# A change to a kernel

A Trainium2 kernel in Tile. Each change is traced through the code before it is run; then its result is given, and at the end why.

## The inputs

From the reference program:

~~~python
kernel_name = 'mk_perceiver_d1_seqx_r2_7e8c6c'
~~~

The reference program's inputs, by name, type and shape:

~~~text
x: float32 [4, 128, 1024]
ctx_2048: float32 [4, 2048, 1024]
L0_xattn_Wq: float32 [1024, 1024]
L0_xattn_bq: float32 [1024]
L0_xattn_Wkv: float32 [1024, 2048]
L0_xattn_bkv: float32 [2048]
L0_xattn_Wp: float32 [1024, 1024]
L0_xattn_bp: float32 [1024]
L0_attn_Wq: float32 [1024, 1024]
L0_attn_bq: float32 [1024]
L0_attn_Wk: float32 [1024, 1024]
L0_attn_bk: float32 [1024]
L0_attn_Wv: float32 [1024, 1024]
L0_attn_bv: float32 [1024]
L0_attn_Wo: float32 [1024, 1024]
L0_attn_bo: float32 [1024]
L0_ffn_gate_up_packed: int32 [5632, 128]
L0_ffn_gate_up_scales: float16 [8, 5632]
L0_ffn_down_packed: int32 [1024, 352]
L0_ffn_down_scales: float16 [22, 1024]
~~~

## The kernel

This version passes the check below. Parts that the changes do not touch are left out, as marked.

~~~python
import math
from contextlib import ExitStack
import numpy as np
import concourse.bass as bass
import concourse.tile as tile
from concourse import bass_isa, mybir
from concourse._compat import with_exitstack
from concourse.bass import ts
from concourse.masks import make_causal_mask, make_identity
F32 = mybir.dt.float32
BF16 = mybir.dt.bfloat16
F16 = mybir.dt.float16
I32 = mybir.dt.int32
I16 = mybir.dt.int16
F32R = mybir.dt.float32r
AF = mybir.ActivationFunctionType
ALU = mybir.AluOpType
AX = mybir.AxisListType
PSUM = bass.MemoryType.PSUM
DRAM = bass.MemoryType.DRAM
P = 128
B, S, C = 4, 128, 1024
NT = B * S // P
NC = C // P
H, D = 16, 64
NP = H // 2
NK = 4 * 2048
KB = NK // 512
KT = NK // P
KC = 2048
NKC = NK // KC
SC = 1024
NSC = NK // SC
NEC = 2
EC = NK // NEC
LAG_T = NSC + 4
LAG_V = NSC + 7
COPIES_DVE = (0, 4)
INNER = 2816
WORDS = INNER // 8
NI = INNER // P
WHOLE = 2
REST = (NI - 8 * WHOLE) // 2
ROUND = 12582912.0
LOWEST = -3.0e38
F16_UNITS = 16777216.0
UP = 4096.0
# ... lines 48 to 50 left out
def tile_perceiver(
    ctx: ExitStack,
    tc: tile.TileContext,
    x,
    ctxT,
    xWq,
    xbq,
    xWkv,
    xbkv,
    xWp,
    xbp,
# ... lines 62 to 76 left out
):
    nc = tc.nc
    const = ctx.enter_context(tc.tile_pool(name="const", bufs=1))
    dram = ctx.enter_context(tc.tile_pool(name="dram", bufs=1, space=DRAM))
    ident = const.tile([P, P], F32, name="ident")
    make_identity(nc, ident)
    k_d = [dram.tile([H, 2, D, KC // 2], BF16, name=f"k_d{c}") for c in range(NKC)]
    sk_d = [dram.tile([H, KC], F32, name=f"sk_d{c}") for c in range(NKC)]
    v_d = dram.tile([NK, C], F32, name="v_d")
    sv_d = dram.tile([1, C], F32, name="sv_d")
    vq_d = dram.tile([NP, P, KT, P], F16, name="vq_d")
    gu_d = dram.tile([2 * NI, P, NC, P], F32, name="gu_d")
    dn_d = dram.tile([2, NI // 2, P, 2, 512], F32, name="dn_d")
    def load_row(pool, row, n, name):
        t = pool.tile([P, n], F32, name=name)
        nc.sync.dma_start(out=t, in_=row.partition_broadcast(P))
        return t
    def transpose_into(psum, dst, src, columns, scale=1.0):
        for g in range(2):
            pt = psum.tile([P, 4, P], F32, name="pt", tag="pt", bufs=2)
            for i in range(4):
                nc.tensor.transpose(pt[:, i, :], columns(src, 4 * g + i), ident)
            nc.scalar.mul(dst[:, 4 * g : 4 * g + 4, :], pt, scale)
    def chunk(src, k):
        return src[:, ts(k, P)]
    def layernorm(pool, xt, xn):
        st = pool.tile([P, 2, nc.vector.BN_STATS_DIM], F32, name="ln_st", tag="ln_st", bufs=2)
        for i in range(2):
            nc.vector.bn_stats(st[:, i, :], xt[:, ts(i, 512)])
        mv = pool.tile([P, 2], F32, name="ln_mv", tag="ln_mv", bufs=2)
        nc.vector.bn_aggr(mv, st)
        rstd = pool.tile([P, 1], F32, name="ln_rstd", tag="ln_rstd", bufs=2)
        nc.vector.tensor_scalar_add(rstd, mv[:, 1:2], 1e-5)
        nc.scalar.activation(rstd, rstd, AF.Sqrt)
        nc.vector.reciprocal(rstd, rstd)
        nc.vector.tensor_scalar(xn, xt, mv[:, 0:1], rstd, ALU.subtract, ALU.mult)
    def matmul_chunks(ps, lhs, rhs):
        for k in range(NC):
            nc.tensor.matmul(ps, lhsT=lhs(k), rhs=rhs(k), start=(k == 0), stop=(k == NC - 1))
    def split(src, hi, lo, df):
        split_hi(src, hi)
        split_lo(src, hi, lo, df)
    def split_hi(src, hi):
        nc.scalar.mul(hi, src, 1.0 - 0.5 / UP)
    def split_lo(src, hi, lo, df):
        nc.vector.tensor_tensor(lo, src, hi, ALU.subtract)
        nc.vector.scalar_tensor_tensor(df, lo, -1.0 - UP, src, ALU.mult, ALU.add)
    def matmul_halves(a, b, lhs, rhs):
        for k in range(NC):
            for i, ps in enumerate((a, a, b)):
                nc.tensor.matmul(
                    ps,
                    lhsT=lhs(i, k),
                    rhs=rhs(i, k),
                    start=(k == 0 and i != 1),
                    stop=(k == NC - 1 and i != 0),
                )
    def heads(t):
        return t.rearrange("p (h d) -> p h d", d=D)
    def quantise(pool, val, n, s_out, out_b, pre=1.0):
        am = pool.tile([P, n], F32, name="am", tag="am", bufs=2)
        nc.vector.tensor_reduce(am, heads(val), AX.X, ALU.max, apply_absolute_value=True)
        if pre != 1.0:
            nc.vector.tensor_scalar_mul(am, am, pre)
        nc.vector.tensor_scalar(s_out, am, 1.0 / 127.0, 1e-8, ALU.mult, ALU.max)
        rs = pool.tile([P, n], F32, name="rs", tag="rs", bufs=2)
        nc.vector.reciprocal(rs, s_out)
        if pre != 1.0:
            nc.vector.tensor_scalar_mul(rs, rs, pre)
        sc = pool.tile([P, n * D], F32, name="qsc", tag="qsc", bufs=1)
        nc.vector.tensor_tensor(
            heads(sc), heads(val), rs.unsqueeze(2).to_broadcast([P, n, D]), ALU.mult
        )
        nc.vector.tensor_scalar(out_b, sc, ROUND, ROUND, ALU.add, ALU.subtract)
    xq = ExitStack()
    qpool = xq.enter_context(tc.tile_pool(name="qpool", bufs=1, side="right"))
    qT = qpool.tile([P, H, NT * P], BF16, name="qT")
    sq = qpool.tile([P, NT, H], F32, name="sq")
    nsq = qpool.tile([P, NT, H], F32, name="nsq")
    kvstack = ExitStack()
    kv_w = kvstack.enter_context(tc.tile_pool(name="kv_w", bufs=1))
    ident_b = kv_w.tile([P, P], BF16, name="ident_b")
    make_identity(nc, ident_b)
    sk = kv_w.tile([P, NKC, H, KC // P], F32, name="sk")
    vmax = kv_w.tile([P, C], F32, name="vmax", tag="vmax")
    nc.vector.memset(vmax, 0.0)
    w_src = xWkv.rearrange("(k p) n -> p k n", p=P)
    def load_halves(i):
        w3 = []
        for k in range(NC):
            raw = kv_w.tile([P, C], F32, name="w_raw", tag="w_raw", bufs=2)
            nc.sync.dma_start(out=raw, in_=w_src[:, k, ts(i, C)])
            parts = [
                kv_w.tile([P, C], F32R, name=f"w_{n}", tag=f"w_{n}", bufs=NC) for n in "hld"
            ]
            split(raw, *parts)
            nc.scalar.mul(parts[1], parts[1], UP)
            w3.append(parts)
        bias = kv_w.tile([P, C], F32, name="bkv", tag="bkv")
        nc.sync.dma_start(out=bias, in_=xbkv[ts(i, C)].partition_broadcast(P))
        return w3, bias
    with tc.tile_pool(name="q_w", bufs=1) as q_w, tc.tile_pool(
        name="q_ps", bufs=2, space=PSUM
    ) as q_ps:
        xts = []
        for t in range(NT):
            xt = q_w.tile([P, C], F32, name=f"xt{t}", tag="xt", bufs=2)
            nc.sync.dma_start(out=xt, in_=x[ts(t, P), :])
            xts.append(xt)
        wq_src = xWq.rearrange("(k p) n -> p k n", p=P)
        wqs = {}
        for n in range(2):
            for k in range(NC):
                wqs[n, k] = q_w.tile([P, 512], F32, name=f"wq{n}_{k}", tag="wq", bufs=NC + 1)
                nc.sync.dma_start(out=wqs[n, k], in_=wq_src[:, k, ts(n, 512)])
        bq = load_row(q_w, xbq, C, "bq")
        halves = load_halves(1)
        xnTs = []
        for t in range(NT):
            xn = q_w.tile([P, C], F32, name=f"xn{t}", tag="xn", bufs=1)
            layernorm(q_w, xts[t], xn)
            xnT = q_w.tile([P, NC, P], F32, name=f"xnT{t}")
            transpose_into(q_ps, xnT, xn, chunk)
            xnTs.append(xnT)
        for n in range(2):
            for t in range(NT):
                ps = q_ps.tile([P, 512], F32, name="q_ps_t", tag="ps")
                matmul_chunks(ps, lambda k: xnTs[t][:, k, :], lambda k: wqs[n, k])
                qf = q_w.tile([P, 512], F32, name="qf", tag="qf", bufs=2)
                nc.vector.tensor_tensor(qf, ps, bq[:, ts(n, 512)], ALU.add)
                qi = q_w.tile([P, 512], BF16, name="qi", tag="qi", bufs=2)
                quantise(q_w, qf, 8, sq[:, t, ts(n, 8)], qi, pre=1.0 / math.sqrt(D))
                pt = q_ps.tile([P, 4, P], BF16, name="q_pt", tag="ptb")
                for p in range(4):
                    nc.tensor.transpose(pt[:, p, :], qi[:, ts(p, P)], ident_b)
                for j in range(2):
                    rows = slice(D * j, D * j + D)
                    nc.scalar.copy(qT[rows, 8 * n + j : 8 * n + 8 : 2, ts(t, P)], pt[rows])
        nc.vector.tensor_scalar_mul(nsq, sq, -1.0)
        nc.scalar.dma_start(out=qT[D:P, 0:H:2, :], in_=qT[0:D, 0:H:2, :])
        nc.scalar.dma_start(out=qT[0:D, 1:H:2, :], in_=qT[D:P, 1:H:2, :])
    kv_c = kvstack.enter_context(tc.tile_pool(name="kv_c", bufs=2))
    kv_t = kvstack.enter_context(tc.tile_pool(name="kv_t", bufs=2))
    kv_ps = kvstack.enter_context(tc.tile_pool(name="kv_ps", bufs=6, space=PSUM))
    tokens = {}
    def load_tokens(s):
        if s < 2 * KT:
            raw = kv_c.tile([P, NC, P], F32, name="c_raw", tag="c_raw")
            nc.sync.dma_start(out=raw, in_=ctxT[s % KT])
            c3 = [kv_c.tile([P, NC, P], F32R, name=f"c_{n}", tag=f"c_{n}") for n in "hld"]
            split(raw, *c3)
            tokens[s] = c3
    def project_tile(s, halves):
        w3, bias = halves
        load_tokens(s + 1)
        c3 = tokens.pop(s)
        f = kv_t.tile([P, C], F32, name="f", tag="f", bufs=2)
        for n in range(2):
            cols = ts(n, 512)
            a = kv_ps.tile([P, 512], F32, name="kv_a", tag="ps")
            b = kv_ps.tile([P, 512], F32, name="kv_b", tag="ps")
            matmul_halves(a, b, lambda i, k: c3[i][:, k, :], lambda i, k: w3[k][i][:, cols])
            fa = kv_t.tile([P, 512], F32, name="fa", tag="fa")
            nc.scalar.mul(fa, a, 1.0 + 1.0 / UP)
            nc.vector.scalar_tensor_tensor(f[:, cols], b, -1.0 / UP, fa, ALU.mult, ALU.add)
        nc.vector.tensor_tensor(f, f, bias, ALU.add)
        return f
    shifts = kv_w.tile([P, 2], I32, name="shifts")
    nc.sync.dma_start(out=shifts, in_=nibbles)
    def load_words(src, rows, cols, g_src, g0):
        words = kv_t.tile([P, 512], I32, name="words", tag="ki")
        scales = kv_t.tile([P, 512], F16, name="scales", tag="scales")
        n = rows.stop - rows.start
        for at in range(0, P, n):
            nc.sync.dma_start(out=words[at : at + n, :], in_=src[rows, cols])
        for g in range(8):
            nc.sync.dma_start(
                out=scales[ts(g, 16), :],
                in_=g_src[g0 + g % (n // 16), cols].partition_broadcast(16),
            )
        return words, scales
    def expand(words, scales, by, n, dst):
        bits = kv_t.tile([P, C], I32, name="bits", tag="vl")
        b3 = bits.rearrange("p (i n) -> p i n", n=n)
        for i, shift in enumerate(by):
            nc.vector.tensor_scalar(
                b3[:, i, :], words, shift, 3, ALU.logical_shift_left, ALU.arith_shift_right
            )
        nc.vector.tensor_scalar(bits, bits, FP4_BITS, None, ALU.bitwise_and)
        w = kv_w.tile([P, C], F32, name="w_ffn", tag="w_raw", bufs=2)
        nc.vector.tensor_tensor(
            w.rearrange("p (i n) -> p i n", n=n),
            b3.bitcast(F16).rearrange("p i (n two) -> p i n two", two=2)[:, :, :, 1],
            scales.unsqueeze(1).to_broadcast([P, len(by), n]),
            ALU.mult,
        )
        nc.gpsimd.dma_start(out=dst, in_=w.rearrange("p (i n) -> p i n", n=n))
    def ffn_weights():
        for u in range(2 * NI):
            if u % 4 == 0:
                words, scales = load_words(gu_packed, slice(0, P), ts(u // 4, 512), gu_scales, 0)
            cols = ts(u % 4, P)
            by = [28 - 4 * i for i in range(8)]
            yield expand(words[:, cols], scales[:, cols], by, P, gu_d[u])
        for n in range(2):
            cols = ts(n, 512)
            for i in range(WHOLE):
                words, scales = load_words(dn_packed, slice(P * i, P * i + P), cols, dn_scales, 8 * i)
                for k in range(0, 8, 2):
                    by = [28 - 4 * k, 24 - 4 * k]
                    yield expand(words, scales, by, 512, dn_d[n, 4 * i + k // 2])
            for q in range(REST):
                w0 = P * WHOLE + 32 * q
                words, scales = load_words(
                    dn_packed, slice(w0, w0 + 32), cols, dn_scales, 8 * WHOLE + 2 * q
                )
                by = [shifts[:, i : i + 1] for i in range(2)]
                yield expand(words, scales, by, 512, dn_d[n, 4 * WHOLE + q])
    load_tokens(0)
    steps = ffn_weights()
    for tt in range(KT):
        f = project_tile(tt, halves)
        for _ in range(2 if tt in (KT // 3, 2 * KT // 3) else 1):
            next(steps, None)
        va = kv_t.tile([P, C], F32, name="va", tag="qsc", bufs=1)
        nc.scalar.activation(va, f, AF.Abs)
        nc.vector.tensor_tensor(vmax, vmax, va, ALU.max)
        nc.gpsimd.dma_start(out=v_d[ts(tt, P), :], in_=f)
    halves = load_halves(0)
    vall = kv_t.tile([P, C], F32, name="vall", tag="qsc", bufs=1)
    nc.gpsimd.partition_all_reduce(vall, vmax, P, bass_isa.ReduceOp.max)
    nc.vector.tensor_scalar(vall, vall, 1.0 / 127.0, 1e-8, ALU.mult, ALU.max)
    rsv = kv_w.tile([P, C], F32, name="rsv", tag="vmax")
    nc.vector.reciprocal(rsv, vall)
    nc.gpsimd.dma_start(out=sv_d, in_=vall[0:1, :])
    vls = {}
    def load_v(tt):
        if tt < KT:
            vls[tt] = kv_t.tile([P, C], F32, name="vl", tag="vl", bufs=2)
            nc.gpsimd.dma_start(out=vls[tt], in_=v_d[ts(tt, P), :])
    def quantise_v(tt):
        if tt % 2 == 0:
            vls["q"] = kv_t.tile([P, NP, 2, P], F16, name="vq", tag="vq", bufs=1)
        vl, vq = vls.pop(tt), vls["q"]
        nc.vector.tensor_tensor(vl, vl, rsv, ALU.mult)
        nc.vector.tensor_scalar(
            vq[:, :, tt % 2, :],
            vl.rearrange("n (p d) -> n p d", d=P),
            ROUND,
            ROUND,
            ALU.add,
            ALU.subtract,
        )
        load_v(tt + 2)
        if tt % 2 == 1:
            nc.gpsimd.dma_start(
                out=vq_d[:, :, tt - 1 : tt + 1, :].rearrange("p n i d -> n p (i d)"),
                in_=vq.rearrange("n p i d -> n p (i d)"),
            )
    def key_scales(c):
        row = kv_t.tile([P, P, 2], F32, name="sk_row", tag="sk_row", bufs=1)
        for e in range(2):
            pt = kv_ps.tile([P, P], F32, name="sk_pt", tag="ps")
            nc.tensor.transpose(
                pt, sk[:, c].rearrange("p h (i e) -> p e h i", e=2)[:, e], ident
            )
            nc.scalar.copy(row[:, :, e], pt)
        nc.gpsimd.dma_start(
            out=sk_d[c].rearrange("h (i n) -> (h i) n", n=2 * P), in_=row.rearrange("p n e -> p (n e)")
        )
    load_v(0)
    load_v(1)
    for tt in range(KT):
        f = project_tile(KT + tt, halves)
        if tt % 2 == 0:
            kst = kv_t.tile([P, NP, 256], BF16, name="kst", tag="kst", bufs=1)
        ki = kv_t.tile([P, C], BF16, name="ki", tag="ki")
        tiles = KC // P
        c, at_tile = divmod(tt, tiles)
        quantise(kv_t, f, H, sk[:, c, :, at_tile], ki)
        pt = kv_ps.tile([P, NP, P], BF16, name="kv_pt", tag="ptb", bufs=2)
        for p in range(NP):
            nc.tensor.transpose(pt[:, p, :], ki[:, ts(p, P)], ident_b)
        nc.scalar.copy(kst.rearrange("p h (n e) -> p h n e", e=2)[:, :, :, tt % 2], pt)
        quantise_v(tt)
        if tt % 2 == 1:
            group, block = divmod(at_tile // 2, SC // 256)
            half, at_block = divmod(block, SC // 512)
            at_key = 512 * group + 256 * at_block
            for j in range(2):
                nc.gpsimd.dma_start(
                    out=k_d[c][j:H:2, half, :, at_key : at_key + 256].rearrange("p d n -> d p n"),
                    in_=kst[D * j : D * j + D],
                )
        if at_tile == 2 and c > 0:
            key_scales(c - 1)
    key_scales(NKC - 1)
    kvstack.close()
    opool_s = ExitStack()
    opool = opool_s.enter_context(tc.tile_pool(name="opool", bufs=1))
    xo = [opool.tile([P, NT, 512], F32, name=f"xo{n}", tag=f"x{n}") for n in range(2)]
    both = opool.tile([P, 2, C], F32, name="sv_bp", tag="x2")
    sv, bp = both[:, 0, :], both[:, 1, :]
    nc.sync.dma_start(out=sv, in_=sv_d[0].partition_broadcast(P))
    nc.sync.dma_start(out=bp, in_=xbp.partition_broadcast(P))
    with tc.tile_pool(name="at", bufs=2) as at, tc.tile_pool(
        name="at_s", bufs=4
    ) as small, tc.tile_pool(name="sc_ps", bufs=2, space=PSUM) as sc_ps, tc.tile_pool(
        name="at_ps", bufs=3, space=PSUM
    ) as at_ps:
        kts, vqs, sks = {}, {}, {}
        def load_keys(h, c):
            kt = at.tile([P, KC // 2], BF16, name=f"kt{h}_{c}", tag="kt", bufs=5)
            nc.sync.dma_start(out=kt, in_=k_d[c][h].rearrange("f d n -> (f d) n"))
            kts[h, c] = kt
        def load_values(p):
            vq = at.tile([P, KT, P], F16, name=f"vq{p}", tag="vq")
            for c in range(NKC):
                part = ts(c, KT // NKC)
                nc.gpsimd.dma_start(out=vq[:, part, :], in_=vq_d[p, :, part, :])
            vqs[p] = vq
        def load_scales(h, g):
            t = at.tile([P, SC], F32, name=f"sk{h}_{g}", tag="sk", bufs=9)
            c, half = divmod(g, 2)
            nc.sync.dma_start(out=t, in_=sk_d[c][h, ts(half, SC)].partition_broadcast(P))
            sks[h, g] = t
        units = [(h, t) for h in range(H) for t in range(NT)]
        state, avs, sums = {}, {}, {}
        def scores(n, g):
            h, t = units[n]
            if g == 0:
                mx = small.tile([P, NSC], F32, name="mx", tag="mx")
                state[n] = {"mx": mx, "e": [], "a": []}
            if g % (NSC // NEC) == 0:
                e = at.tile([P, EC], F32, name="e", tag="e", bufs=3)
                state[n]["e"].append(e)
            ps = sc_ps.tile([P, SC], F32, name="sc", tag="sc")
# ... lines 414 to 432 left out
        def maximum(n):
            h, t = units[n]
            st = state[n]
            m = st["m"] = small.tile([P, 1], F32, name="m", tag="m")
            nc.vector.tensor_reduce(m, st["mx"], AX.X, ALU.max)
            nc.vector.tensor_scalar(
                m, m, nsq[:, t, h : h + 1], math.log(255.0), ALU.mult, ALU.add
            )
            if t == 0:
                sums[h] = small.tile([P, NT, NEC], F32, name="sum", tag="sum")
        def exponentials(n, c):
            h, t = units[n]
            st = state[n]
            a = at.tile([P, EC], I16, name="a", tag="a", bufs=3)
# ... lines 447 to 455 left out
        def transposes(n, g):
            a = state[n]["a"][g // (NSC // NEC)].bitcast(F32)
            at_word = SC // 2 * (g % (NSC // NEC))
            pt = at_ps.tile([P, SC // 256, P], F32, name="a_pt", tag="a_pt")
            for i in range(SC // 256):
                nc.tensor.transpose(
                    pt[:, i, :], a[:, at_word + P * i : at_word + P * i + P], ident
                )
            aT = at.tile([P, SC // 256, P], I32, name="aT", tag="aT", bufs=6)
            copy = nc.vector.tensor_copy if g in COPIES_DVE else nc.scalar.copy
            copy(aT, pt.bitcast(I32))
            state[n]["aT", g] = aT
        def values(n, g):
            h, t = units[n]
            p, j = divmod(h, 2)
            if t == 0 and g == 0:
                avs[h] = at_ps.tile([P, NT, D], F32, name="av", tag="av", bufs=1)
# ... lines 473 to 485 left out
            if t == NT - 1:
                r = small.tile([P, NT], F32, name="r", tag="r")
# ... lines 488 to 507 left out
        def at_step(s):
            return divmod(s, NSC) if 0 <= s < n_steps else None
# ... lines 510 to 531 left out
    xpool = ctx.enter_context(tc.tile_pool(name="xpool", bufs=1, side="right"))
    x1 = xpool.tile([P, NT, C], F32, name="x1")
    sa_s = ExitStack()
    x3_s = ExitStack()
    x3pool = x3_s.enter_context(tc.tile_pool(name="x3pool", bufs=1, side="right"))
    x3 = [x3pool.tile([P, NT, NC, P], F32R, name=f"x3_{c}") for c in "hld"]
    sa = sa_s.enter_context(tc.tile_pool(name="sa", bufs=1))
    sa_d = sa_s.enter_context(tc.tile_pool(name="sa_d", bufs=6))
    sa_f = sa_s.enter_context(tc.tile_pool(name="sa_f", bufs=1))
    sa_w = sa_s.enter_context(tc.tile_pool(name="sa_w", bufs=6))
    sa_ps = sa_s.enter_context(tc.tile_pool(name="sa_ps", bufs=2, space=PSUM))
    agenda = []
    def do(step, fn, *args):
        agenda.append((step, len(agenda), fn, args))
    PARTS = [(xWp, 0), (xWp, 1), (aWv, 0), (aWq, 0), (aWk, 0), (aWq, 1), (aWk, 1), (aWv, 1)]
    PARTS += [(aWo, 0), (aWo, 1)]
    GROUP = NC
    PART = NT * GROUP
# ... lines 550 to 554 left out
    def load_first(k):
        tag = "qT" if k < 4 else ("kT" if k < 6 else "aT")
        w = sa_f.tile([P, 512], F32, name=f"wp0_{k}", tag=tag, bufs=4 if k < 4 else 2)
        nc.sync.dma_start(out=w, in_=w_src2[0][:, k, :])
        w_first[k] = w
    def load_x(t):
        nc.sync.dma_start(out=x1[:, t, :], in_=x[ts(t, P), :])
    def load_bias(b, n):
        row = sa.tile([P, 512], F32, name="row", tag="row", bufs=3)
        nc.sync.dma_start(out=row, in_=b[ts(n, 512)].partition_broadcast(P))
        return row
    def load_pair(h, kp):
        raw = sa_f.tile([P, 2, 512], F32, name="w_raw", tag="w_raw", bufs=2)
        nc.sync.dma_start(out=raw, in_=w_src2[h][:, 2 * kp : 2 * kp + 2, :])
        live["raw", h, kp] = raw
    def split_pair_hi(h, kp):
        w3s[h, kp] = [
            pool.tile([P, 2, 512], F32R, name=f"sw_{c}", tag=f"sw_{c}")
            for pool, c in ((sa_w, "h"), (sa_w, "l"), (sa_d, "d"))
        ]
        split_hi(live["raw", h, kp], w3s[h, kp][0])
    def split_pair(h, kp):
        split_lo(live.pop(("raw", h, kp)), *w3s[h, kp])
    def add_row(t, n, row):
        nc.gpsimd.tensor_tensor(x1[:, t, ts(n, 512)], x1[:, t, ts(n, 512)], row, ALU.add)
    def first_transposes(t):
        xoT = sa.tile([P, NC, P], F32, name="xoT", tag="sc", bufs=3)
        for g in range(2):
            pt = sa_ps.tile([P, 4, P], F32, name="pt", tag="pt", bufs=3)
            for i in range(4):
                nc.tensor.transpose(pt[:, i, :], xo[g][:, t, ts(i, P)], ident)
            nc.scalar.copy(xoT[:, ts(g, 4), :], pt)
        live["xoT", t] = xoT
    def first_split(t):
        hi, lo, df = (x[:, t] for x in x3)
        split(live["xoT", t], hi, lo, df)
        nc.scalar.mul(lo, lo, UP)
    def split_transposes(t, g, chunks):
        pt = sa_ps.tile([P, 4, P], F32, name="pt", tag="pt", bufs=3)
        for i, c in enumerate(chunks):
            nc.tensor.transpose(pt[:, i, :], c, ident)
        hi, lo, df = (x[:, t, ts(g, 4), :] for x in x3)
        split(pt, hi, lo, df)
        nc.scalar.mul(lo, lo, UP)
    def first_step(t, k):
        if k == 0:
            acc[0, t] = sa_ps.tile([P, 512], F32, name="acc_a", tag="a")
        nc.tensor.matmul(
            acc[0, t],
            lhsT=live["xoT", t][:, k, :],
            rhs=w_first[k],
            start=(k == 0),
            stop=(k == NC - 1),
        )
    def product_step(h, t, k):
        if k == 0:
            acc[h, t] = [
                sa_ps.tile([P, 512], F32, name=f"acc_{c}", tag=c) for c in "ab"
            ]
        w3 = w3s[h, k // 2]
        a, b = acc[h, t]
        for i, ps in enumerate((a, a, b)):
# ... lines 617 to 622 left out
            )
    def join(h, t, plus, dst):
        a, b = acc.pop((h, t))
        nc.vector.scalar_tensor_tensor(dst, a, 1.0 + 1.0 / UP, plus, ALU.mult, ALU.add)
        nc.vector.scalar_tensor_tensor(dst, b, -1.0 / UP, dst, ALU.mult, ALU.add)
    def join_residual(h, t, n):
        o = x1[:, t, ts(n, 512)]
        if h == 0:
            nc.vector.tensor_tensor(o, acc.pop((0, t)), o, ALU.add)
        else:
            join(h, t, o, o)
    def stats(t, n):
        if n == 0:
            live["st", t] = sa.tile(
                [P, 2, nc.vector.BN_STATS_DIM], F32, name="ln_st", tag="ln_st", bufs=NT
            )
        nc.vector.bn_stats(live["st", t][:, n, :], x1[:, t, ts(n, 512)])
    def normalise(t, up=1.0):
        mv = sa.tile([P, 2], F32, name="ln_mv", tag="ln_mv", bufs=2)
        nc.vector.bn_aggr(mv, live.pop(("st", t)))
        rstd = sa.tile([P, 1], F32, name="ln_rstd", tag="ln_rstd", bufs=2)
        nc.vector.tensor_scalar(rstd, mv[:, 1:2], 1e-5, up**-2, ALU.add, ALU.mult)
        nc.scalar.activation(rstd, rstd, AF.Sqrt)
        nc.vector.reciprocal(rstd, rstd)
        xn = live["xn", t] = sa.tile([P, C], F32, name="xn", tag="sc", bufs=3)
        nc.vector.tensor_scalar(
            xn, x1[:, t, :], mv[:, 0:1], rstd, ALU.subtract, ALU.mult
        )
    def xn_transposes(t, g, words=False):
        xn = live["xn", t]
        if words:
            cols = [xn.rearrange("p (w n) -> p w n", n=8)[:, :, 4 * g + i] for i in range(4)]
        else:
            cols = [xn[:, ts(4 * g + i, P)] for i in range(4)]
        split_transposes(t, g, cols)
    def join_values(h, t, n, row):
        join(h, t, row[0], vs[n][:, t, :])
    def join_rotary(h, t, row):
        f = live["f", h, t] = sa.tile([P, 512], F32, name="f", tag="f", bufs=1)
        join(h, t, row[0], f)
        rot = sa.tile([P, 512], F32, name="rot", tag="rot", bufs=1)
# ... lines 664 to 677 left out
    def rotary_transposes(h, t, tag, bufs):
        f = live.pop(("f", h, t))
        pt = sa_ps.tile([P, 4, P], F32, name="pt", tag="pt", bufs=3)
        for i in range(4):
            nc.tensor.transpose(pt[:, i, :], f[:, ts(i, P)], ident)
        fT = live[tag, t] = sa_f.tile([P, 4, P], F32, name=tag, tag=tag, bufs=bufs)
        nc.scalar.copy(fT, pt)
    def causal_scores(t, n):
        sc = live["sc", t, n] = sa.tile([P, 8, P], F32, name="sa_sc", tag="sc", bufs=3)
        pss = [sa_ps.tile([P, 4, P], F32, name="sa_scp", tag="pt", bufs=3) for _ in range(2)]
# ... lines 688 to 698 left out
        mx = live["mx", t, n] = sa.tile([P, 8], F32, name="sa_mx", tag="sa_mx", bufs=2)
        nc.vector.tensor_reduce(mx, sc, AX.X, ALU.max)
        nc.vector.tensor_scalar_mul(mx, mx, -1.0 / math.sqrt(D))
    def causal_exponentials(t, n):
        sc, mx = live["sc", t, n], live.pop(("mx", t, n))
        sm = live["sm", t, n] = sa.tile([P, 8], F32, name="sa_sm", tag="sa_sm", bufs=NT)
        for h in range(8):
            nc.scalar.activation(
                sc[:, h, :],
                sc[:, h, :],
                AF.Exp,
                bias=mx[:, h : h + 1],
                scale=1.0 / math.sqrt(D),
                accum_out=sm[:, h : h + 1],
            )
    def causal_transposes(t, n, q):
        sc = live["sc", t, n]
        pt = sa_ps.tile([P, 4, P], F32, name="pt", tag="pt", bufs=3)
        for i in range(4):
            nc.tensor.transpose(pt[:, i, :], sc[:, 4 * q + i, :], ident)
        aT = live["aT", t, n, q] = sa_f.tile([P, 4, P], F32, name="sa_aT", tag="aT", bufs=2)
        nc.scalar.copy(aT, pt)
    def causal_values(t, n, q):
        if q == 0:
            live["po", t, n] = sa_ps.tile([P, 8, D], F32, name="sa_po", tag="po", bufs=1)
# ... lines 724 to 738 left out
    def ao_transposes(t, g):
        split_transposes(t, g, [aos[g][:, t, ts(i, P)] for i in range(4)])
    vs, aos = {}, {}
    def half_tile(which, name, n, tag):
        which[n] = opool.tile([P, NT, 512], F32, name=f"{name}{n}", tag=tag)
    cs = sa.tile([P, 2, D], F32, name="cs")
    mask = sa.tile([P, P], BF16, name="mask")
    rows = {}
    def keep(key, fn, *args):
        rows[key] = fn(*args)
    with tc.manual_schedule():
# ... lines 750 to 823 left out
        for step, _, fn, args in sorted(agenda, key=lambda a: a[:2]):
# ... lines 825 to 827 left out
    with tc.tile_pool(name="ff_t", bufs=2) as ff_t, tc.tile_pool(name="ff", bufs=1) as ff:
        hT = [ff.tile([P, 512], F32, name=f"hT{j}", tag=f"hT{j}") for j in range(NI)]
        ss = ff.tile([P, NT, 2], F32, name="ss")
        def load_ffn(src, n):
            raw = ff_t.tile([P, C], F32, name="fw_raw", tag="fw_raw")
            nc.sync.dma_start(out=raw.rearrange("p (i n) -> p i n", n=n), in_=src)
            parts = [ff_t.tile([P, C], F32R, name=f"fw_{c}", tag=f"fw_{c}") for c in "hld"]
            split(raw, *parts)
            return [t.rearrange("p (i n) -> p i n", n=n) for t in parts]
        def joined(pool, a, b, name):
            fa = ff_t.tile([P, 512], F32, name="fa", tag="fa")
            nc.scalar.mul(fa, a, 1.0 + 1.0 / UP)
            t = pool.tile([P, 512], F32, name=name, tag=name)
            nc.vector.scalar_tensor_tensor(t, b, -1.0 / UP, fa, ALU.mult, ALU.add)
            return t
        with tc.tile_pool(name="ff_g", bufs=2) as ff_g, tc.tile_pool(
            name="gu_ps", bufs=2, space=PSUM
        ) as gu_ps:
            for j in range(NI):
                gu = []
                for i, name in enumerate(("gate", "up")):
                    w3 = load_ffn(gu_d[2 * j + i], P)
                    a, b = (
                        gu_ps.tile([P, 512], F32, name=f"{name}_{c}", tag=f"{name}_{c}")
# ... lines 852 to 857 left out
                sg = ff_g.tile([P, 512], F32, name="sg", tag="sg")
# ... lines 859 to 862 left out
        with tc.tile_pool(name="ff_h", bufs=1) as ff_h, tc.tile_pool(
            name="y_ps", bufs=1, space=PSUM
        ) as y_ps:
            h3 = [[ff_h.tile([P, 512], F32R, name=f"h3_{c}{j}") for c in "hl"] for j in range(NI)]
            y = ff_h.tile([P, NT, C], F32, name="y")
            for n in range(2):
                yab = [
                    [y_ps.tile([P, 512], F32, name=f"y{t}_{c}", tag=f"y{t}_{c}") for c in "ab"]
                    for t in range(NT)
                ]
                for j in range(NI):
                    if n == 0:
# ... lines 875 to 878 left out
                        df = ff.tile([P, 512], F32R, name=f"h3_d{j}", tag=f"hT{j}")
# ... lines 880 to 892 left out
                for t in range(NT):
                    yt = joined(ff_h, *yab[t], "yt")
                    nc.scalar.mul(y[:, t, ts(n, 512)], yt, FP4_UP)
                    sqr = ff_h.tile([P, 512], F32, name="sqr", tag="sqr")
# ... lines 897 to 899 left out
            ms = ff.tile([P, NT], F32, name="ms")
# ... lines 901 to 909 left out
def _rope_table():
    pos = np.arange(S, dtype=np.float32)[:, None]
    exps = -np.arange(0, D, 2, dtype=np.float32) / np.float32(D)
    thetas = np.repeat(np.power(np.float32(10000.0), exps), 2)
    angles = pos * thetas[None, :]
    sin = np.sin(angles)
    sin[:, 0::2] = -sin[:, 0::2]
    return np.stack([np.cos(angles), sin]).astype(np.float32)
# ... lines 918 to 930 left out
def _by_chunk(a):
    a = a.reshape(2, INNER, a.shape[-1])[:, _inner_order()]
    return a.reshape(2, NI, P, -1).transpose(1, 0, 2, 3).reshape(2 * INNER, -1).T
def _nibbles():
    s = np.arange(P, dtype=np.int32)[:, None] // 32
    return 28 - 4 * np.concatenate([s, s + 4], axis=1)
def kernel(**inputs):
# ... lines 938 to 954 left out
    args = [
        nc.dram_tensor(k, v.shape, mybir.dt.from_np(v.dtype), kind="ExternalInput").ap()
        for k, v in arrays.items()
    ]
    args.append(nc.dram_tensor("out", (B * S, C), F32, kind="ExternalOutput").ap())
# ... lines 960 to 964 left out
~~~

## The check

Each version is built for the chip and then run in the instruction-level simulator with its race detector on. The run must end, and the outputs must be finite and agree with the reference within bounds. A version can fail by a data race, a semaphore race, a deadlock, NaN or inf, wrong values, a read of memory that it has not written, or a refusal by the build. The simulator fills memory that was never written with NaN and refuses most reads of bytes that still belong to an earlier tile. Tile gives a tile its slot at its first write; tiles of one tag take their slots in the order in which the code first writes them, while other ready work may be reordered; a deadlock over slots is found when the kernel is built. The race detector takes semaphore waits and drains, with what follows from them, as order. Queue order serves between TensorE's matmuls and transposes, except in the row-tile case below; on another engine it does not order a compute instruction's write after an earlier compute instruction's read, whatever the distance. It also counts as data races, when nothing orders them, two engines on one PSUM bank and 32-partition quadrant, reads included; two matmuls from different row tiles of one tiling mode into one bank and quadrant; and two Pool instructions in which different Q7 cores both read or both write the same 16 partitions, the cores being counted from each operand's start partition. A wait on an engine's compute instruction covers its earlier compute instructions. Most reads of SBUF or PSUM bytes last written under another tensor's name are refused, padding included.

## Change 1, to the kernel above

~~~diff
--- before.py
+++ after.py
@@ -38,10 +38,12 @@
 COPIES_DVE = (0, 4)
 INNER = 2816
 WORDS = INNER // 8
+V_AUTO = KT - 4
+TILE = 2 * NC
+V_QUANT = (5, 54)
 NI = INNER // P
 WHOLE = 2
 REST = (NI - 8 * WHOLE) // 2
-ROUND = 12582912.0
 LOWEST = -3.0e38
 F16_UNITS = 16777216.0
 UP = 4096.0
@@ -143,11 +145,9 @@
         nc.vector.reciprocal(rs, s_out)
         if pre != 1.0:
             nc.vector.tensor_scalar_mul(rs, rs, pre)
-        sc = pool.tile([P, n * D], F32, name="qsc", tag="qsc", bufs=1)
         nc.vector.tensor_tensor(
-            heads(sc), heads(val), rs.unsqueeze(2).to_broadcast([P, n, D]), ALU.mult
+            heads(out_b), heads(val), rs.unsqueeze(2).to_broadcast([P, n, D]), ALU.mult
         )
-        nc.vector.tensor_scalar(out_b, sc, ROUND, ROUND, ALU.add, ALU.subtract)
     xq = ExitStack()
     qpool = xq.enter_context(tc.tile_pool(name="qpool", bufs=1, side="right"))
     qT = qpool.tile([P, H, NT * P], BF16, name="qT")
@@ -157,24 +157,19 @@
     kv_w = kvstack.enter_context(tc.tile_pool(name="kv_w", bufs=1))
     ident_b = kv_w.tile([P, P], BF16, name="ident_b")
     make_identity(nc, ident_b)
-    sk = kv_w.tile([P, NKC, H, KC // P], F32, name="sk")
     vmax = kv_w.tile([P, C], F32, name="vmax", tag="vmax")
     nc.vector.memset(vmax, 0.0)
     w_src = xWkv.rearrange("(k p) n -> p k n", p=P)
-    def load_halves(i):
-        w3 = []
-        for k in range(NC):
-            raw = kv_w.tile([P, C], F32, name="w_raw", tag="w_raw", bufs=2)
-            nc.sync.dma_start(out=raw, in_=w_src[:, k, ts(i, C)])
-            parts = [
-                kv_w.tile([P, C], F32R, name=f"w_{n}", tag=f"w_{n}", bufs=NC) for n in "hld"
-            ]
-            split(raw, *parts)
-            nc.scalar.mul(parts[1], parts[1], UP)
-            w3.append(parts)
-        bias = kv_w.tile([P, C], F32, name="bkv", tag="bkv")
-        nc.sync.dma_start(out=bias, in_=xbkv[ts(i, C)].partition_broadcast(P))
-        return w3, bias
+    def load_chunk(i, k, pool=kv_w, tag="w_raw"):
+        raw = pool.tile([P, C], F32, name="w_raw", tag=tag, bufs=2)
+        nc.sync.dma_start(out=raw, in_=w_src[:, k, ts(i, C)])
+        return raw
+    def halves_of_chunk():
+        return [kv_w.tile([P, C], F32R, name=f"w_{n}", tag=f"w_{n}", bufs=NC) for n in "hld"]
+    def kv_bias(i, n):
+        row = kv_w.tile([P, 512], F32, name="bkv", tag="bkv", bufs=3)
+        nc.sync.dma_start(out=row, in_=xbkv[ts(2 * i + n, 512)].partition_broadcast(P))
+        bias[i].append(row)
     with tc.tile_pool(name="q_w", bufs=1) as q_w, tc.tile_pool(
         name="q_ps", bufs=2, space=PSUM
     ) as q_ps:
@@ -190,7 +185,15 @@
                 wqs[n, k] = q_w.tile([P, 512], F32, name=f"wq{n}_{k}", tag="wq", bufs=NC + 1)
                 nc.sync.dma_start(out=wqs[n, k], in_=wq_src[:, k, ts(n, 512)])
         bq = load_row(q_w, xbq, C, "bq")
-        halves = load_halves(1)
+        w3 = {0: [], 1: []}
+        bias = {0: [], 1: []}
+        for k in range(NC):
+            raw = load_chunk(1, k)
+            w3[1].append(halves_of_chunk())
+            split(raw, *w3[1][k])
+            nc.scalar.mul(w3[1][k][1], w3[1][k][1], UP)
+        for n in range(2):
+            kv_bias(1, n)
         xnTs = []
         for t in range(NT):
             xn = q_w.tile([P, C], F32, name=f"xn{t}", tag="xn", bufs=1)
@@ -204,8 +207,10 @@
                 matmul_chunks(ps, lambda k: xnTs[t][:, k, :], lambda k: wqs[n, k])
                 qf = q_w.tile([P, 512], F32, name="qf", tag="qf", bufs=2)
                 nc.vector.tensor_tensor(qf, ps, bq[:, ts(n, 512)], ALU.add)
+                qn = q_w.tile([P, 512], I16, name="qn", tag="qn", bufs=2)
+                quantise(q_w, qf, 8, sq[:, t, ts(n, 8)], qn, pre=1.0 / math.sqrt(D))
                 qi = q_w.tile([P, 512], BF16, name="qi", tag="qi", bufs=2)
-                quantise(q_w, qf, 8, sq[:, t, ts(n, 8)], qi, pre=1.0 / math.sqrt(D))
+                nc.scalar.copy(qi, qn)
                 pt = q_ps.tile([P, 4, P], BF16, name="q_pt", tag="ptb")
                 for p in range(4):
                     nc.tensor.transpose(pt[:, p, :], qi[:, ts(p, P)], ident_b)
@@ -215,37 +220,52 @@
         nc.vector.tensor_scalar_mul(nsq, sq, -1.0)
         nc.scalar.dma_start(out=qT[D:P, 0:H:2, :], in_=qT[0:D, 0:H:2, :])
         nc.scalar.dma_start(out=qT[0:D, 1:H:2, :], in_=qT[D:P, 1:H:2, :])
-    kv_c = kvstack.enter_context(tc.tile_pool(name="kv_c", bufs=2))
+    kv_c = kvstack.enter_context(tc.tile_pool(name="kv_c", bufs=3))
     kv_t = kvstack.enter_context(tc.tile_pool(name="kv_t", bufs=2))
-    kv_ps = kvstack.enter_context(tc.tile_pool(name="kv_ps", bufs=6, space=PSUM))
-    tokens = {}
+    kv_only = ExitStack()
+    kv_v = kv_only.enter_context(tc.tile_pool(name="kv_v", bufs=2))
+    kv_ps = kvstack.enter_context(tc.tile_pool(name="kv_ps", bufs=8, space=PSUM))
+    raws, tokens, accs, fs = {}, {}, {}, {}
     def load_tokens(s):
         if s < 2 * KT:
-            raw = kv_c.tile([P, NC, P], F32, name="c_raw", tag="c_raw")
-            nc.sync.dma_start(out=raw, in_=ctxT[s % KT])
-            c3 = [kv_c.tile([P, NC, P], F32R, name=f"c_{n}", tag=f"c_{n}") for n in "hld"]
-            split(raw, *c3)
-            tokens[s] = c3
-    def project_tile(s, halves):
-        w3, bias = halves
-        load_tokens(s + 1)
-        c3 = tokens.pop(s)
-        f = kv_t.tile([P, C], F32, name="f", tag="f", bufs=2)
-        for n in range(2):
-            cols = ts(n, 512)
-            a = kv_ps.tile([P, 512], F32, name="kv_a", tag="ps")
-            b = kv_ps.tile([P, 512], F32, name="kv_b", tag="ps")
-            matmul_halves(a, b, lambda i, k: c3[i][:, k, :], lambda i, k: w3[k][i][:, cols])
-            fa = kv_t.tile([P, 512], F32, name="fa", tag="fa")
-            nc.scalar.mul(fa, a, 1.0 + 1.0 / UP)
-            nc.vector.scalar_tensor_tensor(f[:, cols], b, -1.0 / UP, fa, ALU.mult, ALU.add)
-        nc.vector.tensor_tensor(f, f, bias, ALU.add)
-        return f
+            raws[s] = kv_c.tile([P, NC, P], F32, name="c_raw", tag="c_raw", bufs=2)
+            nc.sync.dma_start(out=raws[s], in_=ctxT[s % KT])
+    def tokens_hi(s):
+        tokens[s] = [kv_c.tile([P, NC, P], F32R, name=f"c_{n}", tag=f"c_{n}") for n in "hld"]
+        split_hi(raws[s], tokens[s][0])
+    def tokens_lo(s):
+        split_lo(raws.pop(s), *tokens[s])
+    def project(s, n, k):
+        if k == 0:
+            accs[s, n] = [kv_ps.tile([P, 512], F32, name=f"kv_{c}", tag="ps") for c in "ab"]
+        a, b = accs[s, n]
+        for i, ps in enumerate((a, a, b)):
+            nc.tensor.matmul(
+                ps,
+                lhsT=tokens[s][i][:, k, :],
+                rhs=w3[s < KT][k][i][:, ts(n, 512)],
+                start=(k == 0 and i != 1),
+                stop=(k == NC - 1 and i != 0),
+            )
+    def join(s, n):
+        if n == 0:
+            fs[s] = kv_t.tile([P, C], F32, name="f", tag="f")
+        f = fs[s][:, ts(n, 512)]
+        a, b = accs.pop((s, n))
+        nc.vector.scalar_tensor_tensor(f, a, 1.0 + 1.0 / UP, bias[s < KT][n], ALU.mult, ALU.add)
+        nc.vector.scalar_tensor_tensor(f, b, -1.0 / UP, f, ALU.mult, ALU.add)
+    vas = {}
+    def keep_v(s):
+        nc.gpsimd.dma_start(out=v_d[ts(s, P), :], in_=fs[s])
+        vas[s] = kv_v.tile([P, C], F32, name="va", tag="va", bufs=1)
+        nc.scalar.activation(vas[s], fs.pop(s), AF.Abs)
+    def max_v(s):
+        nc.vector.tensor_tensor(vmax, vmax, vas.pop(s), ALU.max)
     shifts = kv_w.tile([P, 2], I32, name="shifts")
     nc.sync.dma_start(out=shifts, in_=nibbles)
     def load_words(src, rows, cols, g_src, g0):
-        words = kv_t.tile([P, 512], I32, name="words", tag="ki")
-        scales = kv_t.tile([P, 512], F16, name="scales", tag="scales")
+        words = kv_v.tile([P, 512], I32, name="words", tag="words")
+        scales = kv_v.tile([P, 512], F16, name="scales", tag="scales")
         n = rows.stop - rows.start
         for at in range(0, P, n):
             nc.sync.dma_start(out=words[at : at + n, :], in_=src[rows, cols])
@@ -256,7 +276,7 @@
             )
         return words, scales
     def expand(words, scales, by, n, dst):
-        bits = kv_t.tile([P, C], I32, name="bits", tag="vl")
+        bits = kv_v.tile([P, C], I32, name="bits", tag="bits")
         b3 = bits.rearrange("p (i n) -> p i n", n=n)
         for i, shift in enumerate(by):
             nc.vector.tensor_scalar(
@@ -293,84 +313,183 @@
                 by = [shifts[:, i : i + 1] for i in range(2)]
                 yield expand(words, scales, by, 512, dn_d[n, 4 * WHOLE + q])
     load_tokens(0)
+    tokens_hi(0)
+    tokens_lo(0)
     steps = ffn_weights()
-    for tt in range(KT):
-        f = project_tile(tt, halves)
-        for _ in range(2 if tt in (KT // 3, 2 * KT // 3) else 1):
+    for u in range(V_AUTO):
+        load_tokens(u + 1)
+        tokens_hi(u + 1)
+        tokens_lo(u + 1)
+        for n in range(2):
+            for k in range(NC):
+                project(u, n, k)
+            join(u, n)
+        for _ in range(2 if u % 8 == 7 else 1):
             next(steps, None)
-        va = kv_t.tile([P, C], F32, name="va", tag="qsc", bufs=1)
-        nc.scalar.activation(va, f, AF.Abs)
-        nc.vector.tensor_tensor(vmax, vmax, va, ALU.max)
-        nc.gpsimd.dma_start(out=v_d[ts(tt, P), :], in_=f)
-    halves = load_halves(0)
-    vall = kv_t.tile([P, C], F32, name="vall", tag="qsc", bufs=1)
-    nc.gpsimd.partition_all_reduce(vall, vmax, P, bass_isa.ReduceOp.max)
-    nc.vector.tensor_scalar(vall, vall, 1.0 / 127.0, 1e-8, ALU.mult, ALU.max)
-    rsv = kv_w.tile([P, C], F32, name="rsv", tag="vmax")
-    nc.vector.reciprocal(rsv, vall)
-    nc.gpsimd.dma_start(out=sv_d, in_=vall[0:1, :])
-    vls = {}
-    def load_v(tt):
-        if tt < KT:
-            vls[tt] = kv_t.tile([P, C], F32, name="vl", tag="vl", bufs=2)
-            nc.gpsimd.dma_start(out=vls[tt], in_=v_d[ts(tt, P), :])
-    def quantise_v(tt):
-        if tt % 2 == 0:
-            vls["q"] = kv_t.tile([P, NP, 2, P], F16, name="vq", tag="vq", bufs=1)
-        vl, vq = vls.pop(tt), vls["q"]
-        nc.vector.tensor_tensor(vl, vl, rsv, ALU.mult)
-        nc.vector.tensor_scalar(
-            vq[:, :, tt % 2, :],
-            vl.rearrange("n (p d) -> n p d", d=P),
-            ROUND,
-            ROUND,
-            ALU.add,
-            ALU.subtract,
+        keep_v(u)
+        max_v(u)
+    vls, vis, vqs = {}, {}, {}
+    kis, kTs, ksts, sks = {}, {}, {}, {}
+    kv = {}
+    def weight_raw(k):
+        raws["w", k] = load_chunk(0, k, *((kv_v, "bits") if k % 2 else (kv_w, "w_raw")))
+    def weight_hi(k):
+        w3[0].append(halves_of_chunk())
+        split_hi(raws["w", k], w3[0][k][0])
+    def weight_lo(k):
+        split_lo(raws.pop(("w", k)), *w3[0][k])
+    def weight_up(k):
+        nc.scalar.mul(w3[0][k][1], w3[0][k][1], UP)
+    def next_pass():
+        kv_only.close()
+        kv["t"] = kv_only.enter_context(tc.tile_pool(name="kv_k", bufs=2))
+    def scales_of_v():
+        vall = kv_t.tile([P, C], F32, name="vall", tag="f")
+        nc.gpsimd.partition_all_reduce(vall, vmax, P, bass_isa.ReduceOp.max)
+        kv["vall"] = vall
+    def inverse_scales_of_v():
+        vall = kv["vall"]
+        nc.vector.tensor_scalar(vall, vall, 1.0 / 127.0, 1e-8, ALU.mult, ALU.max)
+        kv["rsv"] = kv_w.tile([P, C], F32, name="rsv", tag="vmax")
+        nc.vector.reciprocal(kv["rsv"], vall)
+        nc.gpsimd.dma_start(out=sv_d, in_=vall[0:1, :])
+    def load_v(v):
+        if v < KT:
+            vls[v] = kv_w.tile([P, C], F32, name="vl", tag="w_raw", bufs=2)
+            nc.gpsimd.dma_start(out=vls[v], in_=v_d[ts(v, P), :])
+    def quantise_v(v):
+        vis[v] = kv["t"].tile([P, C], I16, name="vi", tag="vi", bufs=1)
+        nc.vector.tensor_tensor(vis[v], vls.pop(v), kv["rsv"], ALU.mult)
+        load_v(v + 2)
+    def store_v(v):
+        if v % 2 == 0:
+            vqs["q"] = kv["t"].tile([P, NP, 2, P], F16, name="vq", tag="vq", bufs=1)
+        vq = vqs["q"]
+        nc.scalar.copy(vq[:, :, v % 2, :], vis.pop(v).rearrange("n (p d) -> n p d", d=P))
+        if v % 2 == 1:
+            nc.gpsimd.dma_start(
+                out=vq_d[:, :, v - 1 : v + 1, :].rearrange("p n i d -> n p (i d)"),
+                in_=vq.rearrange("n p i d -> n p (i d)"),
+            )
+    def quantise_k(u, n):
+        c, at_tile = divmod(u, KC // P)
+        if n == 0:
+            kis[u] = kv["t"].tile([P, C], I16, name="ki", tag="ki")
+            if at_tile == 0:
+                sks[c] = kv_t.tile([P, H, KC // P], F32, name="sk", tag="sk")
+        f = fs[KT + u][:, ts(n, 512)]
+        quantise(kv_t, f, H // 2, sks[c][:, ts(n, H // 2), at_tile], kis[u][:, ts(n, 512)])
+    def transpose_k(u, n):
+        kT = kTs[u, n] = kv["t"].tile([P, NP // 2, P], I16, name="kT", tag="kT", bufs=3)
+        nc.sync.dma_start_transpose(out=kT, in_=kis[u][:, ts(n, 512)])
+    def store_k(u, n):
+        if u % 2 == 0:
+            ksts[n] = kv["t"].tile([P, NP // 2, 256], BF16, name="kst", tag=f"kst{n}", bufs=1)
+        kst = ksts[n]
+        nc.scalar.copy(
+            kst.rearrange("p h (n e) -> p h n e", e=2)[:, :, :, u % 2], kTs.pop((u, n))
         )
-        load_v(tt + 2)
-        if tt % 2 == 1:
-            nc.gpsimd.dma_start(
-                out=vq_d[:, :, tt - 1 : tt + 1, :].rearrange("p n i d -> n p (i d)"),
-                in_=vq.rearrange("n p i d -> n p (i d)"),
-            )
+        if u % 2 == 1:
+            c, at_tile = divmod(u, KC // P)
+            group, block = divmod(at_tile // 2, SC // 256)
+            half, at_block = divmod(block, SC // 512)
+            at_key = 512 * group + 256 * at_block
+            hs = H // 2 * n
+            for j in range(2):
+                nc.gpsimd.dma_start(
+                    out=k_d[c][
+                        hs + j : hs + H // 2 : 2, half, :, at_key : at_key + 256
+                    ].rearrange("p d n -> d p n"),
+                    in_=kst[D * j : D * j + D],
+                )
     def key_scales(c):
-        row = kv_t.tile([P, P, 2], F32, name="sk_row", tag="sk_row", bufs=1)
+        row = kv["t"].tile([P, P, 2], F32, name="sk_row", tag="sk_row", bufs=1)
         for e in range(2):
             pt = kv_ps.tile([P, P], F32, name="sk_pt", tag="ps")
-            nc.tensor.transpose(
-                pt, sk[:, c].rearrange("p h (i e) -> p e h i", e=2)[:, e], ident
-            )
+            nc.tensor.transpose(pt, sks[c].rearrange("p h (i e) -> p e h i", e=2)[:, e], ident)
             nc.scalar.copy(row[:, :, e], pt)
         nc.gpsimd.dma_start(
             out=sk_d[c].rearrange("h (i n) -> (h i) n", n=2 * P), in_=row.rearrange("p n e -> p (n e)")
         )
-    load_v(0)
-    load_v(1)
-    for tt in range(KT):
-        f = project_tile(KT + tt, halves)
-        if tt % 2 == 0:
-            kst = kv_t.tile([P, NP, 256], BF16, name="kst", tag="kst", bufs=1)
-        ki = kv_t.tile([P, C], BF16, name="ki", tag="ki")
-        tiles = KC // P
-        c, at_tile = divmod(tt, tiles)
-        quantise(kv_t, f, H, sk[:, c, :, at_tile], ki)
-        pt = kv_ps.tile([P, NP, P], BF16, name="kv_pt", tag="ptb", bufs=2)
-        for p in range(NP):
-            nc.tensor.transpose(pt[:, p, :], ki[:, ts(p, P)], ident_b)
-        nc.scalar.copy(kst.rearrange("p h (n e) -> p h n e", e=2)[:, :, :, tt % 2], pt)
-        quantise_v(tt)
-        if tt % 2 == 1:
-            group, block = divmod(at_tile // 2, SC // 256)
-            half, at_block = divmod(block, SC // 512)
-            at_key = 512 * group + 256 * at_block
-            for j in range(2):
-                nc.gpsimd.dma_start(
-                    out=k_d[c][j:H:2, half, :, at_key : at_key + 256].rearrange("p d n -> d p n"),
-                    in_=kst[D * j : D * j + D],
-                )
-        if at_tile == 2 and c > 0:
-            key_scales(c - 1)
-    key_scales(NKC - 1)
+    agenda = []
+    def do(step, fn, *args):
+        agenda.append((step, len(agenda), fn, args))
+    for s in range(V_AUTO, 2 * KT):
+        at = TILE * s
+        if KT - 2 <= s < KT:
+            for k in range(NC):
+                for n in range(2):
+                    do(TILE * (KT - 2) + 4 * k + 2 * (s - KT + 2) + n, project, s, n, k)
+        else:
+            for n in range(2):
+                for k in range(NC):
+                    do(at + NC * n + k, project, s, n, k)
+    at = TILE * V_AUTO
+    do(at - 1, load_tokens, V_AUTO + 1)
+    do(at, load_tokens, V_AUTO + 2)
+    for s, hi, lo in ((V_AUTO + 1, 0.1, 1), (V_AUTO + 2, 2, 4), (V_AUTO + 3, 16.1, 18.2), (KT, 32.3, 34.2)):
+        do(at + hi, tokens_hi, s)
+        do(at + lo, tokens_lo, s)
+        do(at + lo + 1, load_tokens, s + 2)
+    for s in range(V_AUTO, KT - 2):
+        e = TILE * (s + 1)
+        do(e - 7.8, join, s, 0)
+        do(e + 0.2, join, s, 1)
+        do(e + 2.2, keep_v, s)
+        do(e + (4.5 if s < KT - 3 else 17.5), max_v, s)
+    at = TILE * (KT - 2)
+    for k in range(NC):
+        do(at + (k if k < 4 else 4 * k - 10), weight_raw, k)
+        do(at + 4 * k + 4.1, weight_hi, k)
+        do(at + 4 * k + 5.7, weight_lo, k)
+        do(at + (9.6, 13.4, 17.6, 22.8, 26.6, 30.4, 35, 38.6)[k], weight_up, k)
+    at = TILE * KT
+    do(at - 20, kv_bias, 0, 0)
+    do(at - 2.8, join, KT - 2, 0)
+    do(at + 6.6, join, KT - 2, 1)
+    for n in range(2):
+        do(at + 6.7, join, KT - 1, n)
+    do(at + 6.8, kv_bias, 0, 1)
+    do(at + 9, keep_v, KT - 2)
+    do(at + 15.5, max_v, KT - 2)
+    do(at + 16.5, keep_v, KT - 1)
+    do(at + 20, max_v, KT - 1)
+    do(at + 20.5, next_pass)
+    for u in range(KT):
+        at = TILE * (KT + u)
+        s = KT + u
+        if u + 1 < KT:
+            do(at + (6.5 if u == 0 else 0.1), tokens_hi, s + 1)
+            do(at + (7.5 if u == 0 else 2.2), tokens_lo, s + 1)
+        do(at + (8 if u == 0 else 3), load_tokens, s + 3)
+        do(at + (12.4 if u == 0 else 9.6), join, s, 0)
+        do(at + (21.5 if u == 0 else 11.6), quantise_k, u, 0)
+        do(at + TILE + 0.2, join, s, 1)
+        do(at + TILE + (2.2 if u + 1 == KT else 5.6), quantise_k, u, 1)
+        do(at + (22 if u == 0 else 14.2), transpose_k, u, 0)
+        do(at + TILE + (4.6 if u + 1 == KT else 8.2), transpose_k, u, 1)
+        do(at + TILE + (11 if u == 0 else 4), store_k, u, 0)
+        do(at + TILE + (9 if u + 1 == KT else 13), store_k, u, 1)
+        if u % (KC // P) == KC // P - 1:
+            do(at + TILE + (5 if u + 1 == KT else 9.5), key_scales, u // (KC // P))
+    at = TILE * (KT + 2)
+    do(at, scales_of_v)
+    do(at + TILE + 14.5, inverse_scales_of_v)
+    for v in range(2):
+        do(at + TILE + v, load_v, v)
+    first, last = V_QUANT
+    done = 0
+    for u in range(first, last):
+        at = TILE * (KT + u)
+        upto = -(-KT * (u + 1 - first) // (last - first))
+        for i, v in enumerate(range(done, upto)):
+            do(at + 8 + 6 * i, quantise_v, v)
+            do(at + 10 + 6.2 * i, store_v, v)
+        done = upto
+    with tc.manual_schedule():
+        for step, _, fn, args in sorted(agenda, key=lambda a: a[:2]):
+            fn(*args)
+    kv_only.close()
     kvstack.close()
     opool_s = ExitStack()
     opool = opool_s.enter_context(tc.tile_pool(name="opool", bufs=1))
~~~

### Trace

1. The diff, hunk by hunk.
 - Constants: `V_AUTO` = 60, `TILE` = 16, `V_QUANT` = (5, 54); `ROUND` goes.
 - `quantise`: the `qsc` tile and the add/subtract go; the product lands directly in `out_b`.
 - Weights: `load_halves` becomes `load_chunk`, `halves_of_chunk`, `kv_bias` (tag `bkv`, 3 slots of 512 columns).
 - Query phase: `qn` in I16, then a ScalarE copy to BF16 `qi`.
 - Pools: `kv_c` at 3 buffers, `c_raw` at 2, new `kv_v`, `kv_ps` at 8 banks.
 - Projection: split into `tokens_hi`, `tokens_lo`, `project`, `join`, `keep_v`, `max_v`; expansion tiles move to `kv_v`.
 - Loops: 60 automatic V tiles, then an agenda under `manual_schedule`, with `next_pass` replacing `kv_v` by `kv_k`, DMA transposes of keys, and V quantised through I16.

2. Names. `KT` and `NC` precede their use. `w3[s < KT]` indexes keys 0 and 1 by a bool, which hashes alike. `join`, `do`, `agenda` and `sks` are rebound later, but the agenda has run by then. No printed line still reads `ROUND`; `exponentials` and the other left-out lines are not judged.

3. Expansion count. `ffn_weights` yields 44 + 2·(8 + 3) = 66 times. The loop makes 60 calls plus one extra for u = 7, 15, ..., 55, giving 67. Every `gu_d` and `dn_d` block is written before `kv_v` closes.

4. SBUF in bytes. `ident` 512; `qpool` 16384 + 512; `kv_w` 256 + 4096 + 8192 + 98304 + 6144 + 32 = 117024; `kv_c` 9·4096 + 8192 = 45056; `kv_t` 8192 + 2048 + 128 = 10368; `kv_v` 4096 + 4096 + 2048 + 8192 = 18432. The sum is 208288. The Trainium skill's SBUF page gives about 208 KiB usable, so about 4,500 remain. `kv_k` is 2048 + 4096 + 4096 + 3072 + 4096 + 1024 = 18432, the same. `q_w` with its neighbours stays near 194000.

5. PSUM. `kv_ps` takes all 8 banks; `q_ps` is closed and tag `ptb` is gone. Pairs (62,0), (62,1), (63,0), (63,1) start at steps 992 to 995 and need 8 slots. (61,0) is joined at 984.2 and (61,1) at 992.2, before the second pair at 993. `project(64, 0, 0)` at 1024 follows `join(62, 0)` at 1021.2, whose last matmul is at 1020. `project(64, 1, 0)` at 1032 follows the joins at 1030.6 and 1030.7. `key_scales` adds 2 to at most 4 open. No wait points forward.

6. Tokens. `c_raw` has 2 slots: 61 loads at 959, 62 at 960, 63 at 962 after `tokens_lo(61)` at 961, 64 at 965 after 964, 65 at 979.2 after 978.2, 66 at 995.2 after 994.2, 67 at 1032 after 1031.5. Steady state loads s+3 at +3 after lo(s+1) at +2.2. The split tags have 3 slots: 63 at 976.1 reuses 60, whose last matmul is 975; 64 at 992.3 reuses 61 (991); 65 at 1030.5 reuses 62 (last at 1021); 67 at 1056.1 reuses 64 (1039). The last load is s = 127 at u = 60. All close.

7. Does a key weight overwrite a value weight still needed? `weight_hi(k)` is at 992 + 4k + 4.1; the last V reader, `project(63, 1, k)`, is at 992 + 4k + 3. Lo is at +5.7, and `weight_up` follows each lo: 9.6 against 5.7, up to 38.6 against 33.7. `project(64, 0, 7)` at 1031 comes after `weight_up(7)` at 1030.6. Raw chunks 4 to 7 at 998, 1002, 1006 and 1010 each follow the lo that frees their slot (997.7, 1001.7, 1005.7, 1009.7). `weight_up` scales lo only after `df` is computed.

8. Bias. Slots hold (1,0), (1,1), (0,0); (0,1) at 1030.8 reuses (1,0), last read by `join(63, 0)` at 1030.7. `join(64, 1)` reads it at 1040.2. The algebra a(1+1/UP) + bias − b/UP equals the old sum. Each instruction has one PSUM input, within the PSUM page's limit for VectorE.

9. The pool swap. The last `kv_v` uses are `weight_lo(7)` at 1025.7 and `max_v(63)` at 1044. `next_pass` is at 1044.5, and the first `kv["t"]` use is `quantise_k(0, 0)` at 1045.5. `kv_v` is the top SBUF pool on its side; `kv_ps` lies in another space. The single `va` slot is written at 978.2, 994.2, 1033, 1040.5 and read at 980.5, 1009.5, 1039.5, 1044.

10. Tag `f`, 2 slots. f(64) at 1036.4 follows `keep_v(62)` at 1033; f(65) at 1049.6 follows `keep_v(63)` at 1040.5. `vall` at 1056 takes f(64)'s slot, last read at 1045.6. f(66) at 1065.6 takes f(65)'s, last read at 1061.6. f(67) is first written at 1081.6, while `vall` is still read and rewritten at 1086.5. Is that a deadlock? f(66) was last read by `quantise_k(2, 1)` at 1077.6, so one slot is free. Slots come from a free pool at first write, so f(67) takes that one. A strict rotation would hang here, which makes this the tightest slot. f(68) at 1097.6 finds `vall` released.

11. Keys. `ki(u)` is written at +11.6 and at +21.6, transposed at +14.2 and +24.2; `ki(u+2)` comes at +43.6. `kT` has 3 slots; stores at +20 and +29 precede the third request. For u = 0 the order is 1045.5, 1045.6, 1046, 1048.2, 1051, 1053. For u = 63, `quantise_k(63, 1)` at +18.2 precedes the transpose at +20.6, the store at +25 and `key_scales(3)` at +21. `sks[c]` gets 16 columns for both head halves before `key_scales`. `hs + j : hs + 8 : 2` gives the same four heads as pair blocks 4n to 4n+3.

12. The transpose. Dtype is 2 bytes, 128 partitions, destination SBUF, issued from `nc.sync`. The DMA page allows exactly that and warns of two transposing streams in flight; all transposes here are on one queue, and no remote writes exist. The layout kT[d, p, n] = ki[n, 128p + d] matches the old `pt`.

13. V pass. `vmax` is complete at 1044, reduced at 1056, and `rsv` reuses its slot at 1086.5. The first `quantise_v` is at 16·69 + 8 = 1112. The schedule ceil(64(u−4)/49) gives 2 tiles at u = 5 and reaches 64 at u = 53. `vi` has one slot: 8, 10, 14, 16.2, then 24. `load_v(v + 2)` follows the read that frees its `w_raw` slot.

14. Rounding. Values lie within about ±127, so I16 holds them and BF16 and F16 copies are exact. Whether fp32 to I16 rounds to nearest is something the Trainium skill does not say. The passing kernel already has an I16 attention tile `a`, but its writer is left out. Truncation would widen the quantisation error; nothing printed shows truncation.

15. Weighing. No printed line gives a forward wait, an unwritten read or an overflow. The riskiest new access is the write of f(67) while `vall` lives, closed by `quantise_k(2, 1)` releasing f(66) at 1077.6. Next come I16 rounding and the builder's acceptance of the 3-D transpose output. The forecast is a pass.

Verdict before the run: it passes the check (chance of passing: 77 in 100).

### Result

The version passed the check. It also gave the right result on a Trainium2 chip.

## Why change 1 passed

A near version produced NaN or inf:

~~~text
NonfiniteError: ki_6143 has 32363 nan elements, 49.38201904296875%
~~~

From that version to this one:

~~~diff
--- before.py
+++ after.py
@@ -381,6 +381,6 @@
         quantise(kv_t, f, H // 2, sks[c][:, ts(n, H // 2), at_tile], kis[u][:, ts(n, 512)])
     def transpose_k(u, n):
-        kT = kTs[u, n] = kv["t"].tile([P, NP // 2, P], F16, name="kT", tag="kT", bufs=3)
-        nc.sync.dma_start_transpose(out=kT, in_=kis[u][:, ts(n, 512)].bitcast(F16))
+        kT = kTs[u, n] = kv["t"].tile([P, NP // 2, P], I16, name="kT", tag="kT", bufs=3)
+        nc.sync.dma_start_transpose(out=kT, in_=kis[u][:, ts(n, 512)])
     def store_k(u, n):
         if u % 2 == 0:
@@ -388,5 +388,5 @@
         kst = ksts[n]
         nc.scalar.copy(
-            kst.rearrange("p h (n e) -> p h n e", e=2)[:, :, :, u % 2], kTs.pop((u, n)).bitcast(I16)
+            kst.rearrange("p h (n e) -> p h n e", e=2)[:, :, :, u % 2], kTs.pop((u, n))
         )
         if u % 2 == 1:
~~~

The place nearest to failing is the key transpose. `quantise` writes the scaled keys straight into `kis[u]`, an I16 tile. `transpose_k` moves them by `nc.sync.dma_start_transpose(out=kT, in_=kis[u][:, ts(n, 512)])` into an I16 `kT`, and `nc.scalar.copy` then converts integers to BF16 values.

The near version differs only in viewing the same bytes as F16 around the transpose. The integers from -127 to -1 are 0xFF81 to 0xFFFF. Read as F16, each has an all-ones exponent and a nonzero mantissa, which is NaN. Zero and the positive integers up to 127 are finite.

The message counts 32363 NaN elements at 49.38%, a total of 65536 = 128 · 512, exactly one `kis[u][:, ts(n, 512)]` operand. Just under half fits the negative share of rounded keys. The bitcast back to I16 comes too late, because the check names `ki_6143`, the source.

The deciding rule, that an operand is tested for finiteness in the dtype of its view, comes from the message. The Trainium skill's DMA page lists bf16 and fp16 for the ucode transpose path and does not name int16. Its acceptance is shown by the build and the chip run. The near version on a chip: not run.

The trace in hindsight. The forecast was right. The nearest deciding steps are 11 and 12: I16 keys pass through an I16 transpose in a workable order. Step 12 is false in "The DMA page allows exactly that": the page says 2-byte (bf16, fp16) only on the ucode path and does not name int16. It also never asked how the bits read as a float, the near version's fault. The counts recompute: 66 yields against 67 calls, 208288 bytes, about 4,500 left, and the agenda times of steps 5 to 11. Step 14 left fp32 to I16 rounding open and leaned on the left-out `exponentials`; right values settle it as accurate enough. The result also settles the 3-D transpose output and the slot of f(67) that step 10 took from the free pool.

To carry over. When integer data is routed through a DMA transpose, check the dtype of the source view as well as its width: small negative int16 values viewed as F16 are NaN and trip the finite check even if only bits are moved.
